# Decoder layer with self-attention, cross-attention and routed low-rank feed-forward

A Trainium2 kernel in raw Bass, and a series of changes to it. Each change is traced through the code, then its result is given.

The kernel runs self-attention over groups of five batches (`over_groups`), with one step per head group and batch, and then cross-attention and a feed-forward block with routed low-rank additions, again group by group. SP loads rows and weights by DMA; ACT and DVE split operands into a high half and the remainder as a low half, and PE forms each split product from three matmuls. All PSUM work shares the eight banks of `ps`, and SBUF is cut out of one tensor `mem`. The twenty pieces of `B_PIECES`, the split weights of the second part, are staged in two slots of `stage_b` and split beside the last self-attention group and the first cross-attention. Each engine runs its own stream, ordered by the counting semaphores in `s` and `c`, whose targets are computed from group, step and tile numbers.

## The inputs

The reference program's inputs, by name, type and shape:

~~~text
x: float32 [32, 100, 512]
ctx_512: float32 [32, 361, 128]
L0_attn_wq: float32 [512, 16, 128]
L0_attn_wk: float32 [512, 16, 128]
L0_attn_wv: float32 [512, 16, 128]
L0_attn_wo: float32 [16, 128, 512]
L0_attn_q_scale: float32 [128]
L0_attn_k_scale: float32 [128]
L0_xattn_Wq: float32 [512, 512]
L0_xattn_Wkv_expand: float32 [1024, 128]
L0_xattn_Wout: float32 [512, 512]
L0_ffn_Wg: float32 [1408, 512]
L0_ffn_Wu: float32 [1408, 512]
L0_ffn_Wd: float32 [512, 1408]
L0_ffn_Wr: float32 [8, 512]
L0_ffn_Ag: float32 [8, 16, 512]
L0_ffn_Bg: float32 [8, 1408, 16]
L0_ffn_Au: float32 [8, 16, 512]
L0_ffn_Bu: float32 [8, 1408, 16]
L0_ffn_Ad: float32 [8, 16, 1408]
L0_ffn_Bd: float32 [8, 512, 16]
~~~

## The kernel

This version passes the check below. Parts that the changes do not touch are left out, as marked.

~~~python
from contextlib import ExitStack
import numpy as np
import concourse.bass as bass
from concourse import mybir
ALU = mybir.AluOpType
ACT = mybir.ActivationFunctionType
AX = mybir.AxisListType
F32 = mybir.dt.float32
F16 = mybir.dt.float16
BF16 = mybir.dt.bfloat16
P = 128
S = 100
E = 512
KC = E // P
H = 16
D = 128
HG = 4
NHG = H // HG
GB = 5
X_SCALE = 16.0
W_SCALE = 64.0
V_SCALE = 8.0
F = 1408
FC = F // P
NE = 8
R = 16
L = 128
CD = E // H
CV_SCALE = 32.0
H_SCALE = 8.0
LORA = 2.0
BLOCK = KC * 4 * HG * D
MEM = 53200
def tiles_of(nb):
    n = -(-nb * S // P)
    assert nb * S % n == 0
    return n, nb * S // n
# ... lines 38 to 41 left out
def first_tiles(nb, count, ahead):
    nt, tm = tiles_of(nb)
    return [Tile(count + t, 0, t, tm, ahead) for t in range(nt)]
# ... lines 45 to 61 left out
def decoder_layer(nc, x, wq, wk, wv, wo, q_scale, k_scale, ctxT_in, cwq, cwkv_in, cwo, wg, wu, wd,
                  ag, au, ad, bg, bu, bd, wr, x1, out):
    NB = x.shape[0] // S
    FULL, REST = NB // GB, NB % GB
    NT, TM = tiles_of(GB)
    GS = GB * S
    with ExitStack() as ctx:
        def sb(name, shape, dt):
            return ctx.enter_context(nc.sbuf_tensor(name, shape, dt))
        def sem(name):
            return ctx.enter_context(nc.semaphore(name))
        mem = sb("mem", [P, MEM], F32)
        class Cut:
            def __init__(self, at):
                self.at = at
# ... lines 77 to 177 left out
        rt = {n: cut([NT, NE]) for n in ("l", "p", "a", "b")}
        col = {n: cut([NT]) for n in ("m", "d", "r", "w1", "w2")}
        sel = cut([4, NT, NE])
        ps = ctx.enter_context(nc.psum_tensor("ps", [P, 8, 512], F32))
        ps_qk, ps_T = ps[:, 0:2, :], ps[:, 2:4, :]
        ps_vw, ps_s, ps_pT, ps_o = (ps[:, b, :] for b in range(4, 8))
        names = ("ident0 ident half scales wld0 wld1 wld2 wld3 wld4 wld5 whi wlo qkl qks "
                 "xin xres bst mv var rstd xn lnT xhi xlo "
                 "xTc qkp raw sq ss ms rr qkn qkT qTe kTe vp ve s mx sub exp den rden norm pTp pTe "
                 "o ohi olo w add x1")
        s = {n: sem("s_" + n) for n in names.split()}
        names = ("wld0 wld1 whi wlo wkv mask rank y yn_in ctx out bst mv var rstd yn lnT lnhi lnlo "
                 "qp qpe ck cke v ve sc mx sub exp den rden norm pT pTe pv ohi olo w x2 "
                 "rl top rexp chain spread mT mTe a am ahi alo base gb sg0 ub lora gs us sgs "
                 "h hhi hlo ad dt dsum dhi dlo yp add moved")
        c = {n: sem("c_" + n) for n in names.split()}
        block = ctx.enter_context(nc.Block())
        N_STEP, N_QK = NHG * GB, NHG * NT
        STATS_AT, NORM_AT, TURN_AT = N_STEP - 11, N_STEP - 10, (N_STEP - 8, N_STEP - 7)
        def turned_at(n, nxt):
            return [t for t in range(tiles_of(nxt)[0]) if n == TURN_AT[t // 2]] if nxt else []
        def over_groups(eng, group):
            with eng.Fori(0, FULL - 1) as g:
                group(g, GB, GB)
            group(FULL - 1, GB, REST)
            if REST:
                group(FULL, REST, 0)
        LN_STATS_CHUNK, LN_ROWS_CHUNK = FC - 5, FC - 4
        OUT_PIECES = NT * (FC + 1)
        OUT_AT, OUT_AFTER = {}, (5, 7)
        for nb in (GB, REST):
            n = (OUT_PIECES - sum(OUT_AFTER)) // (nb + 1) // 6
            OUT_AT[nb] = [[0, 0, 0, 0, 6 * n]] + [[n, n, n, n, 2 * n]] * (nb - 1) + [[n, n, n, 0, 3 * n]]
            assert sum(map(sum, OUT_AT[nb])) + sum(OUT_AFTER) == OUT_PIECES
        def out_tiles_at(b, nb, last_nb):
            done = [sum(map(sum, OUT_AT[nb][:n])) // (FC + 1) for n in (max(b - 1, 0), b)]
            return range(*done) if last_nb else range(0)
        QP_BANKS = (0, 1, 4, 5)
# ... lines 216 to 220 left out
        LAST = NHG - 1
        PIECES = ([(m, hg) for hg in range(LAST) for m in range(3)]
                  + [(3, hg) for hg in range(LAST)] + [(m, LAST) for m in range(4)])
        N_STAGED = 4 * LAST
        SPLIT_AT = (6, 8, 10, 12, 14)
# ... lines 226 to 230 left out
        B_PIECES = []
        def flat(ap):
            return ap if len(ap.shape) == 2 else ap.rearrange("p a b -> p (a b)")
        def add_pieces(hi, lo, src, chunks, width):
            step = max(1, 2048 // width)
            src = src.rearrange("(c p) n -> p c n", p=P)
            for a in range(0, chunks, step):
                b = min(chunks, a + step)
                B_PIECES.append((flat(hi)[:, a * width:b * width], flat(lo)[:, a * width:b * width],
                                 src[:, a:b, :], (b - a), width))
        for args in ((cwq_hi, cwq_lo, cwq, KC, E), (cwo_hi, cwo_lo, cwo, KC, E),
                     (wr_hi, wr_lo, wr, KC, NE), (ag_hi, ag_lo, ag, KC, P),
                     (au_hi, au_lo, au, KC, P), (ad_hi, ad_lo, ad, FC, P),
                     (bg_hi, bg_lo, bg, 1, F), (bu_hi, bu_lo, bu, 1, F),
                     (wg_hi, wg_lo, wg, KC, F), (wu_hi, wu_lo, wu, KC, F),
                     (bd_hi, bd_lo, bd, 1, E), (wd_hi, wd_lo, wd, FC, E)):
            add_pieces(*args)
        assert len(B_PIECES) == 20
        B_FIRST = 6
        B_IN_A = 12
        def beside_step(n, nb, place, nxt):
            k, i = divmod(n - 1, nb)
            if nxt or n <= nb or n > 3 * nb or i > 1:
                return []
            return [6 * k - 6 + 3 * i + place]
        def beside_first(b):
            return range(len(B_PIECES))[B_IN_A + 2 * b:B_IN_A + 2 * b + 2]
        def block_of(n):
            return next(k for k, (pieces, _) in enumerate(block_ends) if n < pieces)
        LINKS = 18
        def piece(m, hg, hi):
            if m < 3:
                return (wqkv_hi if hi else wqkv_lo)[hg][:, :, m, :]
            return (wo_hi if hi else wo_lo)[hg][:, :, :]
        @block.sync
        def _(sp):
            def rows_of(dram, t0, nb):
                nt, tm = tiles_of(nb)
                return dram[bass.ds(t0, nt * tm), :].rearrange("(t p) e -> p t e", p=tm)
            def load(buffer, src, nb, signal):
                nt, tm = tiles_of(nb)
                sp.dma_start(buffer[0:tm, 0:nt, :], src).then_inc(s[signal], 16)
            def keys_of(b0, nb, skip=0):
                return ctxT_in[skip:, :, 0:S][bass.ds(b0, nb), :, :].rearrange("b l k -> l b k")
            def load_rows(buffer, src, nb, signal):
                nt, tm = tiles_of(nb)
                sp.dma_start(buffer[0:tm, 0:nt, :], src).then_inc(c[signal], 16)
            def load_keys(src, nb):
                sp.dma_start(ctxT[:, 0:nb * S].rearrange("l (b k) -> l b k", b=nb),
                             src).then_inc(c["ctx"], 16)
            def load_pieces(first, last, group_start=0):
                for n in range(first, last):
                    _, _, src, chunks, width = B_PIECES[n]
                    if n >= 2:
                        sp.wait_ge(c["wlo"], n - 1)
                    if n == 3:
                        sp.wait_ge(s["w"], group_start + tiles_of(REST or GB)[0])
                        sp.dma_start(cwkv[:, :], cwkv_in).then_inc(c["wkv"], 16)
                    sp.dma_start(stage_b[:, n % 2, 0:chunks * width].rearrange(
                        "p (c n) -> p c n", c=chunks), src).then_inc(c[f"wld{n % 2}"], 16)
            def group(g, nb, nxt):
                nt, tm = tiles_of(nb)
                t0 = sp.snap(g * GS) if nxt == GB else g * GS
                ahead = rows_of(x[GS:, :], t0, nxt) if nxt else None
                if nxt:
                    sp.wait_ge(s["lnT"], g * NT + nt)
                    load(xin, ahead, nxt, "xin")
                else:
                    sp.wait_ge(s["xTc"], 2 * g + 2)
                    load_pieces(0, B_IN_A, g * N_QK)
                    sp.wait_ge(s["w"], g * N_QK + 3 * nt)
                    load_rows(yn, rows_of(x1, 0, GB), GB, "yn_in")
                    load_keys(keys_of(0, GB), GB)
                sp.wait_ge(s["add"], g * N_QK + NHG * nt)
                b0 = sp.snap(g * GB) if nxt == GB else g * GB
                sp.dma_start(rows_of(x1, b0 * S, nb), xres[0:tm, 0:nt, :]).then_inc(s["x1"], 16)
                sp.wait_ge(s["x1"], g * 16 + 16)
                if nxt:
                    load(xres, ahead, nxt, "xres")
            load(xin, rows_of(x, 0, GB), GB, "xin")
            sp.dma_start(qks[:, 0:1], q_scale).then_inc(s["scales"], 16)
            sp.dma_start(qks[:, 1:2], k_scale).then_inc(s["scales"], 16)
            for n, (m, hg) in enumerate(PIECES):
                if 4 <= n < N_STAGED:
                    sp.wait_ge(s["wlo"], n - 3)
                elif n >= N_STAGED + 2:
                    sp.wait_ge(s["wlo"], n - 1)
                elif n == N_STAGED + 1:
                    sp.wait_ge(s["lnT"], NT)
                src = (w_src[m][:, :, hg * 512:(hg + 1) * 512] if m < 3
                       else wo_src[:, hg * HG:(hg + 1) * HG, :])
                stage, slot, _ = stage_of(n)
                sp.dma_start(stage, src).then_inc(s[f"wld{slot}"], 16)
            sp.wait_ge(s["wlo"], len(PIECES))
            load(xres, rows_of(x, 0, GB), GB, "xres")
            over_groups(sp, group)
# ... lines 327 to 348 left out
        def _(pool):
# ... lines 350 to 382 left out
            def group(g, nb, nxt):
                proj, _, _ = attention_plan(nb, nxt)
                b_step, b_qk, steps = g * N_STEP, g * N_QK, NHG * nb
                for n in range(steps):
                    for tile in (proj[n - 1] if n else []):
                        if nb > tiles_of(nb)[0]:
                            rms_power(b_qk, tile)
                    if n + 1 < steps or nxt:
                        norm(b_step, n + 1)
                    if nb == tiles_of(nb)[0]:
                        for tile in proj[n]:
                            rms_power(b_qk, tile)
                    if nxt and n == STATS_AT:
                        ln_power(g + 1, nxt)
# ... lines 397 to 405 left out
            def layer(g, nb, nxt):
# ... lines 407 to 423 left out
                if nxt:
                    cross_attention(g + 1, nxt, nb)
            def cross_attention(g, nb, last_nb):
                nt, tm = tiles_of(nb)
                for b in range(nb):
                    for i in range(4):
                        pool.wait_ge(c["rden"], g * 4 * GB + 4 * b + i + 1)
                        pool.tensor_tensor(cprobs[0:S, i, :, :], cprobs[0:S, i, :, :],
                                           crden[0:S, i, :].unsqueeze(2).to_broadcast([S, HG, S]),
                                           ALU.mult).then_inc(c["norm"], 1)
                for t in range(nt):
                    power(t, t + 1, tm, g * (NT + 1) + t + 2)
                if last_nb:
                    pool.wait_ge(c["out"], g * 16)
                pool.wait_ge(c["x2"], g * NT + nt)
                pool.tensor_tensor(y[0:tm, 0:nt, :], yn[0:tm, 0:nt, :],
                                   one[0:tm, :].unsqueeze(2).to_broadcast([tm, nt, E]),
                                   ALU.mult).then_inc(c["moved"], 1)
# ... lines 442 to 445 left out
        def _(act):
            def split_hi(first, last):
                for n in range(first, last):
                    stage, slot, fills = stage_of(n)
                    act.wait_ge(s[f"wld{slot}"], 16 * fills)
                    if n == N_STAGED:
                        act.wait_ge(s["wlo"], N_STAGED)
                    act.activation(piece(*PIECES[n], True), stage, ACT.Copy,
                                   scale=W_SCALE).then_inc(s["whi"], 1)
            def split_b_hi(n):
                hi, _, _, chunks, width = B_PIECES[n]
                act.wait_ge(c[f"wld{n % 2}"], 16 * (n // 2 + 1))
                if n in (0, 6, 12, 16):
                    act.wait_ge(s["w"], (FULL - (not REST)) * N_QK
                                + (block_of(n) + 1) * tiles_of(REST or GB)[0])
                act.activation(hi, stage_b[:, n % 2, 0:chunks * width], ACT.Copy,
                               scale=W_SCALE).then_inc(c["whi"], 1)
            def rows_hi(b_t, t, tm):
                act.wait_ge(s["lnT"], b_t + t + 1)
                act.activation(xTn_hi[:, :, t * tm:(t + 1) * tm],
                               ps_T[:, t % 2, 0:KC * tm].rearrange("p (c t) -> p c t", c=KC),
                               ACT.Copy).then_inc(s["xhi"], 1)
            def take_raw(b_qk, tile):
                u, tm = tile.count, tile.tm
                src = ps_qk[0:tm, :, :].rearrange("p a (h d) -> p (a h) d", d=D)
                act.wait_ge(s["qkp"], b_qk + u + 1)
                if u:
                    act.wait_ge(s["ss"], b_qk + u)
                act.activation(sq[0:tm, :, :], src, ACT.Square).then_inc(s["sq"], 1)
                if u >= 2:
                    act.wait_ge(s["qkT"], b_qk + u - 1)
                act.activation(qk[0:tm, u % 2, :, :], src, ACT.Copy).then_inc(s["raw"], 1)
            def take_qT(b_qk, tile):
                act.wait_ge(s["qkT"], b_qk + tile.count + 1)
                act.activation(qkT[:, 0, :, tile.cols],
                               ps_T[:, 0, 0:HG * tile.tm].rearrange("p (h t) -> p h t", h=HG),
                               ACT.Copy, scale=qks[:, 2:3]).then_inc(s["qTe"], 1)
            def exponentials(b_step, n):
                act.wait_ge(s["sub"], b_step + n + 1)
                act.activation(probs[0:S, n % 2, :, :], probs[0:S, n % 2, :, :],
                               ACT.Exp).then_inc(s["exp"], 1)
            def take_v(b_step, n):
                act.wait_ge(s["vp"], b_step + n + 1)
                if n >= 2:
                    act.wait_ge(s["o"], b_step + n - 1)
                act.activation(v[0:S, n % 2, :], ps_vw[0:S, :], ACT.Copy,
                               scale=V_SCALE / (X_SCALE * W_SCALE)).then_inc(s["ve"], 1)
            def group(g, nb, nxt):
                proj, turn, _ = attention_plan(nb, nxt)
                b_step, b_qk, steps = g * N_STEP, g * N_QK, NHG * nb
                for n in range(steps):
                    b = n % nb
                    act.wait_ge(s["pTp"], b_step + n + 1)
                    if n:
                        act.wait_ge(s["o"], b_step + n)
                    act.activation(pT[0:S, :, :], ps_pT[0:S, 0:HG * S].rearrange(
                        "p (h t) -> p h t", h=HG), ACT.Copy).then_inc(s["pTe"], 1)
                    if n + 1 < steps or nxt:
                        exponentials(b_step, n + 1)
                        take_v(b_step, n + 1)
                    for t in turned_at(n, nxt):
                        rows_hi(g * NT + NT, t, tiles_of(nxt)[1])
                    for n_b in beside_step(n, nb, 0, nxt):
                        split_b_hi(n_b)
                    act.wait_ge(s["o"], b_step + n + 1)
                    act.activation(oT_hi[:, :, b * S:(b + 1) * S],
                                   ps_o[:, 0:HG * S].rearrange("p (h t) -> p h t", h=HG),
                                   ACT.Copy).then_inc(s["ohi"], 1)
                    for n_b in beside_step(n, nb, 1, nxt):
                        split_b_hi(n_b)
                    for tile in proj[n]:
                        take_raw(b_qk, tile)
                    for tile in turn[n]:
                        take_qT(b_qk, tile)
                    for n_b in beside_step(n, nb, 2, nxt):
                        split_b_hi(n_b)
            for t in range(NT):
                rows_hi(0, t, TM)
            split_hi(0, SPLIT_AT[0])
            tiles = first_tiles(GB, 0, True)
            for tile in tiles:
                take_raw(0, tile)
                if tile.t:
                    take_qT(0, tiles[tile.t - 1])
                split_hi(SPLIT_AT[tile.t], SPLIT_AT[tile.t + 1])
            take_qT(0, tiles[-1])
            exponentials(0, 0)
            take_v(0, 0)
            split_hi(SPLIT_AT[-1], len(PIECES))
            over_groups(act, group)
            def row_hi(count, t, tm, bank):
                act.wait_ge(c["lnT"], count + t + 1)
                act.activation(yT_hi[:, :, t * tm:(t + 1) * tm],
                               ps[:, bank, 0:KC * tm].rearrange("p (c t) -> p c t", c=KC),
                               ACT.Copy).then_inc(c["lnhi"], 1)
            def cross_attention(g, nb, last_nb):
                nt, tm = tiles_of(nb)
                gs = nb * S
                for t in range(nt):
                    row_hi(g * 2 * NT, t, tm, t % 2)
                for b in range(nb):
                    act.wait_ge(c["v"], g * GB + b + 1)
                    act.activation(cv[0:S, b, :], ps[0:S, 2 + b % 2, :], ACT.Copy,
                                   scale=CV_SCALE).then_inc(c["ve"], 1)
                if last_nb:
                    act.wait_ge(c["dsum"], g)
                    act.activation(d_hi[:, 0:last_nb * S], tmp[:, 0, 0:last_nb * S],
                                   ACT.Copy).then_inc(c["dhi"], 1)
                for m in range(KC):
                    act.wait_ge(c["qp"], g * KC + m + 1)
                    act.activation(qpT[:, m, 0:gs], ps[:, QP_BANKS[m], 0:gs], ACT.Copy,
                                   scale=float(CD) ** -0.5 / (X_SCALE * W_SCALE)
                                   ).then_inc(c["qpe"], 1)
                for b in range(nb + 1):
                    for i in range(4):
                        if b:
                            r = 4 * (b - 1) + i
                            act.wait_ge(c["pT"], g * 4 * GB + r + 1)
                            if r >= 2:
                                act.wait_ge(c["pv"], g * 4 * GB + r - 1)
                            act.activation(cpT[0:S, r % 2, :, :],
                                           ps[0:S, 4 + i % 2, 0:HG * S].rearrange(
                                               "p (h t) -> p h t", h=HG),
                                           ACT.Copy).then_inc(c["pTe"], 1)
                        if b < nb:
                            act.wait_ge(c["sub"], g * 4 * GB + 4 * b + i + 1)
                            act.activation(cprobs[0:S, i, :, :], cprobs[0:S, i, :, :],
                                           ACT.Exp).then_inc(c["exp"], 1)
                    for n in (beside_first(b) if not last_nb else []):
                        split_b_hi(n)
                    if b:
                        act.wait_ge(c["pv"], g * 4 * GB + 4 * b)
                        act.activation(coT_hi[:, :, (b - 1) * S:b * S],
                                       ps[:, 6, 0:KC * S].rearrange("p (c t) -> p c t", c=KC),
                                       ACT.Copy).then_inc(c["ohi"], 1)
                for t in range(nt):
                    row_hi(g * 2 * NT + nt, t, tm, t)
            def layer(g, nb, nxt):
# ... lines 584 to 588 left out
                for k in range(4):
                    act.wait_ge(c["mT"], g * 4 + k + 1)
                    act.activation(msk[:, k, 0:gs], ps[:, 2 + k % 2, 0:gs],
                                   ACT.Copy).then_inc(c["mTe"], 1)
                for i in range(4):
                    act.wait_ge(c["am"], g * 4 + i + 1)
                    act.activation(am_hi[:, i, 0:gs], tmp[:, i, 0:gs], ACT.Copy).then_inc(c["ahi"], 1)
                def half_h(i, jj):
                    act.wait_ge(c["h"], g * 3 * FC + 3 * jj + i + 1)
                    if i and jj:
                        act.wait_ge(c["ad"], g * FC + jj)
                    act.activation(hb_hi[:, jj, 0:gs] if i == 0 else hs_hi[:, i - 1, 0:gs],
                                   hh[:, i, 0:gs], ACT.Copy).then_inc(c["hhi"], 1)
                for j in range(FC):
                    act.wait_ge(c["base"], g * 2 * FC + 2 * j + 1)
                    if j:
                        act.wait_ge(c["gs"], g * 2 * FC + 2 * j)
                    act.activation(gb[:, 0:gs], ps[:, 0, 0:gs], ACT.Copy).then_inc(c["gb"], 1)
                    if j:
                        act.wait_ge(c["h"], g * 3 * FC + 3 * (j - 1) + 1)
# ... lines 609 to 633 left out
        def _(dve):
# ... lines 635 to 640 left out
            def split_b_lo(n):
                hi, lo, _, chunks, width = B_PIECES[n]
                dve.wait_ge(c["whi"], n + 1)
                dve.scalar_tensor_tensor(out=lo, in0=stage_b[:, n % 2, 0:chunks * width],
                                         scalar=W_SCALE, in1=hi, op0=ALU.mult,
                                         op1=ALU.subtract).then_inc(c["wlo"], 1)
# ... lines 647 to 665 left out
            def rows_lo(b_t, t, tm):
                dve.wait_ge(s["xhi"], b_t + t + 1)
                dve.tensor_tensor(xTn_lo[:, :, t * tm:(t + 1) * tm],
                                  ps_T[:, t % 2, 0:KC * tm].rearrange("p (c t) -> p c t", c=KC),
                                  xTn_hi[:, :, t * tm:(t + 1) * tm],
                                  ALU.subtract).then_inc(s["xlo"], 1)
            def next_rows(b_t, nb):
                cols = slice(0, nb * S)
                dve.wait_ge(s["xlo"], b_t + tiles_of(nb)[0])
                dve.tensor_copy(xT_hi[:, :, cols], xTn_hi[:, :, cols]).then_inc(s["xTc"], 1)
                dve.tensor_copy(xT_lo[:, :, cols], xTn_lo[:, :, cols]).then_inc(s["xTc"], 1)
# ... lines 677 to 684 left out
            def scale_qk(b_qk, tile):
                u, i, tm = tile.count, tile.count % 2, tile.tm
                dve.wait_ge(s["rr"], b_qk + u + 1)
                dve.wait_ge(s["raw"], b_qk + u + 1)
                dve.tensor_tensor(qk[0:tm, i, :, :], qk[0:tm, i, :, :],
                                  rr[0:tm, i, :].unsqueeze(2).to_broadcast([tm, 2 * HG, D]),
                                  ALU.mult).then_inc(s["qkn"], 1)
            def take_kT(b_qk, tile):
                dve.wait_ge(s["qkT"], b_qk + tile.count + 1)
                dve.tensor_copy(qkT[:, 1, :, tile.cols],
                                ps_T[:, 1, 0:HG * tile.tm].rearrange("p (h t) -> p h t", h=HG)
                                ).then_inc(s["kTe"], 1)
# ... lines 697 to 706 left out
            def inverse_sum(b_step, n):
                dve.wait_ge(s["exp"], b_step + n + 1)
                dve.tensor_reduce(den[0:S, :], probs[0:S, n % 2, :, :], AX.X,
                                  ALU.add).then_inc(s["den"], 1)
                if n:
                    dve.wait_ge(s["norm"], b_step + n)
                dve.wait_ge(s["den"], b_step + n + 1)
                dve.reciprocal(rden[0:S, :], den[0:S, :]).then_inc(s["rden"], 1)
# ... lines 715 to 732 left out
            def norm_row(out_rows, t, tm, rstd_count):
                _, mv, _, rstd = stats
                dve.wait_ge(c["rstd"], rstd_count)
                dve.tensor_scalar(out_rows[0:tm, t, :], yn[0:tm, t, :], mv[0:tm, t, 0:1],
                                  rstd[0:tm, t:t + 1], ALU.subtract, ALU.mult).then_inc(c["yn"], 1)
            def row_lo(count, t, tm, bank):
                dve.wait_ge(c["lnhi"], count + t + 1)
                dve.tensor_tensor(yT_lo[:, :, t * tm:(t + 1) * tm],
                                  ps[:, bank, 0:KC * tm].rearrange("p (c t) -> p c t", c=KC),
                                  yT_hi[:, :, t * tm:(t + 1) * tm], ALU.subtract).then_inc(c["lnlo"], 1)
            def first_stats(g, nb):
                nt, tm = tiles_of(nb)
                dve.wait_ge(c["yn_in"], g * 16 + 16)
                row_stats(g * 2 * NT, 0, nt, tm)
            def first_rows(g, nb):
                nt, tm = tiles_of(nb)
                for t in range(nt):
                    norm_row(yn, t, tm, g * (NT + 1) + 1)
            def group(g, nb, nxt):
# ... lines 752 to 754 left out
                for n in range(steps):
# ... lines 756 to 762 left out
                    for tile in ready:
                        mean_square(b_qk, tile)
                    if n + 1 < steps or nxt:
                        inverse_sum(b_step, n + 1)
                    for tile in ready:
                        scale_qk(b_qk, tile)
                    for t in turned_at(n, nxt):
                        rows_lo(g * NT + NT, t, tiles_of(nxt)[1])
                    for n_b in beside_step(n, nb, 0, nxt):
                        split_b_lo(n_b)
                    b = n % nb
                    dve.wait_ge(s["ohi"], b_step + n + 1)
                    dve.tensor_tensor(oT_lo[:, :, b * S:(b + 1) * S],
                                      ps_o[:, 0:HG * S].rearrange("p (h t) -> p h t", h=HG),
                                      oT_hi[:, :, b * S:(b + 1) * S],
                                      ALU.subtract).then_inc(s["olo"], 1)
                    for n_b in beside_step(n, nb, 1, nxt):
                        split_b_lo(n_b)
# ... lines 781 to 787 left out
                        ln_rows(g + 1, nxt)
                    if nxt and n == steps - 2:
                        dve.wait_ge(s["vp"], b_step + steps)
                        next_rows(g * NT + NT, nxt)
                    for tile in turn[n]:
                        take_kT(b_qk, tile)
                    for n_b in beside_step(n, nb, 2, nxt):
                        split_b_lo(n_b)
                if not nxt:
                    first_stats(0, GB)
                    first_rows(0, GB)
                for w in wo_at[steps - 1]:
                    add_wo(b_qk, w, w % nt, tm)
# ... lines 801 to 804 left out
            next_rows(0, GB)
            dve.wait_ge(s["scales"], 32)
            dve.tensor_tensor(qks[:, 2:3], qks[:, 0:1], qks[:, 1:2], ALU.mult).then_inc(s["qks"], 1)
            split_lo(0, SPLIT_AT[0])
            tiles = first_tiles(GB, 0, True)
# ... lines 810 to 820 left out
            def add_out(g, t, tm):
                if t == 0:
                    dve.wait_ge(c["moved"], g + 1)
                dve.wait_ge(c["yp"], g * NT + t + 1)
                dve.scalar_tensor_tensor(out=y[0:tm, t, :], in0=ps[0:tm, 7, :],
                                         scalar=1 / (H_SCALE * W_SCALE), in1=y[0:tm, t, :],
                                         op0=ALU.mult, op1=ALU.add).then_inc(c["add"], 1)
            def sum_down(g, gs):
                dve.wait_ge(c["ad"], g * FC + FC)
                for i in range(2):
                    dve.scalar_tensor_tensor(out=tmp[:, i, 0:gs], in0=ps[:, 6 + i, 0:gs],
                                             scalar=LORA / W_SCALE, in1=msk[:, 2 + i, 0:gs],
                                             op0=ALU.mult, op1=ALU.mult).then_inc(c["dt"], 1)
                dve.wait_ge(c["dt"], g * 2 + 2)
                dve.tensor_tensor(tmp[:, 0, 0:gs], tmp[:, 0, 0:gs], tmp[:, 1, 0:gs],
                                  ALU.add).then_inc(c["dsum"], 1)
                dve.wait_ge(c["dhi"], g + 1)
                dve.tensor_tensor(d_lo[:, 0:gs], tmp[:, 0, 0:gs], d_hi[:, 0:gs],
                                  ALU.subtract).then_inc(c["dlo"], 1)
            def cross_attention(g, nb, last_nb):
# ... lines 841 to 868 left out
                def sum_probs(b, i):
                    n = g * 4 * GB + 4 * b + i
                    dve.wait_ge(c["exp"], n + 1)
                    dve.tensor_reduce(cden[0:S, i, :], cprobs[0:S, i, :, :], AX.X,
                                      ALU.add).then_inc(c["den"], 1)
                    dve.wait_ge(c["den"], n + 1)
                    dve.reciprocal(crden[0:S, i, :], cden[0:S, i, :]).then_inc(c["rden"], 1)
                def add_residual(t):
                    dve.wait_ge(c["w"], g * NT + t + 1)
                    dve.scalar_tensor_tensor(out=yn[0:tm, t, :], in0=ps[0:tm, t, :],
                                             scalar=1 / (CV_SCALE * W_SCALE), in1=yn[0:tm, t, :],
                                             op0=ALU.mult, op1=ALU.add).then_inc(c["x2"], 1)
                    dve.wait_ge(c["x2"], g * NT + t + 1)
                    row_stats(g * 2 * NT + nt + t, t, t + 1, tm)
                def norm(t):
                    norm_row(nrm, t, tm, g * (NT + 1) + t + 2)
                early = early_tiles(nb)
                for b in range(nb + 1):
                    for t in out_tiles_at(b, nb, last_nb):
                        add_out(g - 1, t, tiles_of(last_nb)[1])
                    if b < nb:
                        for i in range(4):
                            shift_scores(b, i)
                            if i:
                                sum_probs(b, i - 1)
                        sum_probs(b, 3)
                        for n in (beside_first(b) if not last_nb else []):
                            split_b_lo(n)
                    else:
                        dve.wait_ge(c["y"], g * 16 + 16)
                        for k, t in enumerate(early):
                            add_residual(t)
                            if k == 1:
                                norm(early[0])
# ... lines 903 to 919 left out
            def layer(g, nb, nxt):
# ... lines 921 to 928 left out
                def wide(name):
                    return col[name][0:tm, 0:nt].unsqueeze(2).to_broadcast([tm, nt, NE])
# ... lines 931 to 966 left out
                def lo_h(i, j):
                    dve.wait_ge(c["hhi"], g * 3 * FC + 3 * j + i + 1)
                    hi = hb_hi[:, j, 0:gs] if i == 0 else hs_hi[:, i - 1, 0:gs]
                    lo = hb_lo[:, j, 0:gs] if i == 0 else hs_lo[:, i - 1, 0:gs]
                    dve.tensor_tensor(lo, hh[:, i, 0:gs], hi, ALU.subtract).then_inc(c["hlo"], 1)
                for j in range(FC):
                    if j:
                        lo_h(1, j - 1)
                        lo_h(2, j - 1)
                    for i in (1, 2):
# ... lines 977 to 980 left out
                        dve.tensor_tensor(gate[:, i, 0:gs], ps[:, 2 * i, 0:gs], gb[:, 0:gs],
                                          ALU.add).then_inc(c["gs"], 1)
                        dve.wait_ge(c["ub"], g * FC + j + 1)
                        dve.scalar_tensor_tensor(out=up[:, i - 1, 0:gs], in0=ps[:, 2 * i + 1, 0:gs],
                                                 scalar=H_SCALE / (X_SCALE * W_SCALE),
                                                 in1=ub[:, 0:gs], op0=ALU.mult,
                                                 op1=ALU.add).then_inc(c["us"], 1)
                        if i == 1:
                            lo_h(0, j)
# ... lines 990 to 995 left out
                if nxt:
                    cross_attention(g + 1, nxt, nb)
                else:
                    sum_down(g, gs)
                    for t in range(nt):
                        add_out(g, t, tm)
            cross_attention(0, GB, 0)
            over_groups(dve, layer)
        @block.tensor
        def _(pe):
            pe.wait_ge(s["ident"], 1)
            def three(out_ap, pairs, first=True):
                mm = None
                for i, (ah, al, bh, bl) in enumerate(pairs):
                    pe.matmul(out_ap, ah, bh, start=(i == 0), stop=False)
                    pe.matmul(out_ap, ah, bl, start=False, stop=False)
                    mm = pe.matmul(out_ap, al, bh, start=False, stop=(i == len(pairs) - 1))
                return mm
            def turn_rows(b_t, t, tm, b_qk=0, turned=0):
                pe.wait_ge(s["xn"], b_t + t + 1)
                if turned:
                    pe.wait_ge(s["qTe"], b_qk + turned)
                    pe.wait_ge(s["kTe"], b_qk + turned)
                if t >= 2:
                    pe.wait_ge(s["xlo"], b_t + t - 1)
                for c_ in range(KC):
                    mm = pe.transpose(ps_T[:, t % 2, c_ * tm:(c_ + 1) * tm],
                                      xin[0:tm, t, c_ * P:(c_ + 1) * P], ident[0:tm, 0:tm])
                mm.then_inc(s["lnT"], 1)
            def project_qk(b_qk, b_t, tile):
                u, tm = tile.count, tile.tm
                hi, lo = (xTn_hi, xTn_lo) if tile.ahead else (xT_hi, xT_lo)
                if tile.ahead:
                    pe.wait_ge(s["xlo"], b_t + tile.t + 1)
                if u:
                    pe.wait_ge(s["raw"], b_qk + u)
                for m in range(2):
                    mm = three(ps_qk[0:tm, m, :], [
                        (hi[:, e, tile.cols], lo[:, e, tile.cols],
                         wqkv_hi[tile.hg][:, e, m, :], wqkv_lo[tile.hg][:, e, m, :])
                        for e in range(KC)])
                mm.then_inc(s["qkp"], 1)
            def turn_qk(b_qk, tile):
                u, tm = tile.count, tile.tm
                pe.wait_ge(s["qkn"], b_qk + u + 1)
                if u:
                    pe.wait_ge(s["qTe"], b_qk + u)
                    pe.wait_ge(s["kTe"], b_qk + u)
                for m in range(2):
                    for h in range(HG):
                        mm = pe.transpose(ps_T[:, m, h * tm:(h + 1) * tm],
                                          qk[0:tm, u % 2, m * HG + h, :], ident[0:tm, 0:tm])
                mm.then_inc(s["qkT"], 1)
# ... lines 1049 to 1058 left out
            def project_v(b_step, n, hg, b):
                three(ps_vw[0:S, :], [
                    (xT_hi[:, e, b * S:(b + 1) * S], xT_lo[:, e, b * S:(b + 1) * S],
                     wqkv_hi[hg][:, e, 2, :],
                     wqkv_lo[hg][:, e, 2, :])
                    for e in range(KC)]).then_inc(s["vp"], 1)
            def group(g, nb, nxt):
                nt, tm = tiles_of(nb)
                proj, turn, wo_at = attention_plan(nb, nxt)
                b_step, b_qk, steps = g * N_STEP, g * N_QK, NHG * nb
                added = turned = rows = 0
                def turn_tiles(n):
                    nonlocal turned
                    for tile in turn[n]:
                        if nxt and n >= TURN_AT[0]:
                            pe.wait_ge(s["xlo"], g * NT + NT + rows)
                        turn_qk(b_qk, tile)
                        turned = tile.count + 1
                for n in range(steps):
                    hg, b = (n + 1) // nb, (n + 1) % nb
                    own = n + 1 < steps
                    if own:
                        scores(b_step, b_qk, n + 1, nb, b, hg * nt + -(-S * (b + 1) // tm) - 1)
                    elif nxt:
                        scores(b_step, b_qk, steps, nxt, 0, N_QK)
# ... lines 1084 to 1090 left out
                    if own or nxt:
                        pe.wait_ge(s["ve"], b_step + n + 1)
                        if added:
                            pe.wait_ge(s["add"], b_qk + added)
                        if own:
                            project_v(b_step, n + 1, hg, b)
                        else:
                            pe.wait_ge(s["xTc"], g * 2 + 4)
                            project_v(b_step, n + 1, 0, 0)
                    for t in turned_at(n, nxt):
                        turn_rows(g * NT + NT, t, tiles_of(nxt)[1], b_qk, turned)
                        rows = t + 1
                    pe.wait_ge(s["pTe"], b_step + n + 1)
                    pe.wait_ge(s["ve"], b_step + n + 1)
                    if n:
                        pe.wait_ge(s["olo"], b_step + n)
                    for h in range(HG):
                        mm = pe.matmul(ps_o[:, h * S:(h + 1) * S],
                                       v[0:S, n % 2, h * D:(h + 1) * D],
                                       pT[0:S, h, :], start=True, stop=True)
                    mm.then_inc(s["o"], 1)
                    for tile in proj[n]:
                        project_qk(b_qk, g * NT + NT, tile)
                    late = (own or nxt) and (nb == nt or not proj[n])
                    if not late:
                        turn_tiles(n)
                    for w in wo_at[n]:
                        h_, t = w // nt, w % nt
                        b_last = -(-(t + 1) * tm // S) - 1
                        pe.wait_ge(s["olo"], b_step + h_ * nb + b_last + 1)
                        pe.wait_ge(s["ve"], b_step + n + 1 + (own or nxt > 0))
                        if w:
                            pe.wait_ge(s["add"], b_qk + w)
                        three(ps_vw[0:tm, :], [
                            (oT_hi[:, h, t * tm:(t + 1) * tm], oT_lo[:, h, t * tm:(t + 1) * tm],
                             wo_hi[h_][:, h, :], wo_lo[h_][:, h, :])
                            for h in range(HG)]).then_inc(s["w"], 1)
                        added += 1
                        if late:
                            turn_tiles(n)
                            late = False
                    if late:
                        turn_tiles(n)
                if nxt:
                    pe.wait_ge(s["add"], b_qk + NHG * nt)
            for t in range(NT):
                turn_rows(0, t, TM)
            pe.wait_ge(s["wlo"], 2)
            tiles = first_tiles(GB, 0, True)
            for tile in tiles:
# ... lines 1141 to 1144 left out
            scores(0, 0, 0, GB, 0, 0)
            pe.wait_ge(s["xTc"], 2)
            pe.wait_ge(s["wlo"], 3)
            project_v(0, 0, 0, 0)
            pe.wait_ge(s["wlo"], len(PIECES))
            over_groups(pe, group)
            pe.wait_ge(s["add"], (FULL - (not REST)) * N_QK
                       + NHG * tiles_of(REST or GB)[0])
            pe.wait_ge(c["wlo"], B_FIRST)
            pe.wait_ge(c["wkv"], 16)
            pe.wait_ge(c["mask"], 5)
            pe.wait_ge(c["rank"], NE)
            def turn_row(count, src, t, tm, bank):
                pe.wait_ge(c["yn"], count + t + 1)
                for e in range(KC):
                    mm = pe.transpose(ps[:, bank, e * tm:(e + 1) * tm],
                                      src[0:tm, t, e * P:(e + 1) * P], ident[0:tm, 0:tm])
                mm.then_inc(c["lnT"], 1)
            def wide(out_ap, w_hi, w_lo, a, b, gs):
                return three(out_ap, [(w_hi[:, e, a:b], w_lo[:, e, a:b],
                                       yT_hi[:, e, 0:gs], yT_lo[:, e, 0:gs]) for e in range(KC)])
            def project_out(g, piece, tm):
# ... lines 1167 to 1170 left out
                elif j == 0:
                    pe.wait_ge(c["add"], g * NT + t)
                h_hi, h_lo, w_hi, w_lo = ((hb_hi[:, j, a:b], hb_lo[:, j, a:b], wd_hi[:, j, :],
                                           wd_lo[:, j, :]) if j < FC else
# ... lines 1175 to 1343 left out
def kernel(x, ctx_512, L0_attn_wq, L0_attn_wk, L0_attn_wv, L0_attn_wo, L0_attn_q_scale,
# ... lines 1345 to 1348 left out
    def rows(w):
        return np.asarray(w).reshape(-1, np.asarray(w).shape[-1])
    B = x.shape[0]
# ... lines 1352 to 1376 left out
    args = [nc.dram_tensor(f"in_{n}", a.shape, F32, kind="ExternalInput").ap()
            for n, a in laid.items()]
    args.append(nc.dram_tensor("x1", (B * S, E), F32, kind="Internal").ap())
    args.append(nc.dram_tensor("out", (B * S, E), F32, kind="ExternalOutput").ap())
# ... lines 1381 to 1384 left out
~~~

## The check

Each version is built for the chip and then run in the instruction-level simulator with its race detector on. The run must end, and the outputs must be finite and agree with the reference within bounds. A version can fail by a data race (a PSUM bank conflict among them), a semaphore race, a deadlock, NaN or inf, wrong values, a read of memory that it has not written, or a refusal by the build. The simulator fills memory that was never written with NaN and refuses most reads of bytes that still belong to an earlier tile.

## Change 1, to the kernel above

~~~diff
--- before.py
+++ after.py
@@ -181,7 +181,7 @@
         ps = ctx.enter_context(nc.psum_tensor("ps", [P, 8, 512], F32))
         ps_qk, ps_T = ps[:, 0:2, :], ps[:, 2:4, :]
         ps_vw, ps_s, ps_pT, ps_o = (ps[:, b, :] for b in range(4, 8))
-        names = ("ident0 ident half scales wld0 wld1 wld2 wld3 wld4 wld5 whi wlo qkl qks "
+        names = ("ident0 ident half scales wld0 wld1 wld2 wld3 wld4 wld5 whi wlo qks "
                  "xin xres bst mv var rstd xn lnT xhi xlo "
                  "xTc qkp raw sq ss ms rr qkn qkT qTe kTe vp ve s mx sub exp den rden norm pTp pTe "
                  "o ohi olo w add x1")
@@ -193,6 +193,7 @@
         c = {n: sem("c_" + n) for n in names.split()}
         block = ctx.enter_context(nc.Block())
         N_STEP, N_QK = NHG * GB, NHG * NT
+        LAST_QK, LAST_NT = (FULL if REST else FULL - 1) * N_QK, tiles_of(REST or GB)[0]
         STATS_AT, NORM_AT, TURN_AT = N_STEP - 11, N_STEP - 10, (N_STEP - 8, N_STEP - 7)
         def turned_at(n, nxt):
             return [t for t in range(tiles_of(nxt)[0]) if n == TURN_AT[t // 2]] if nxt else []
@@ -246,8 +247,8 @@
                      (bd_hi, bd_lo, bd, 1, E), (wd_hi, wd_lo, wd, FC, E)):
             add_pieces(*args)
         assert len(B_PIECES) == 20
-        B_FIRST = 6
-        B_IN_A = 12
+        B_FIRST = block_ends[0][0]
+        B_IN_A = block_ends[1][0]
         def beside_step(n, nb, place, nxt):
             k, i = divmod(n - 1, nb)
             if nxt or n <= nb or n > 3 * nb or i > 1:
@@ -278,13 +279,13 @@
             def load_keys(src, nb):
                 sp.dma_start(ctxT[:, 0:nb * S].rearrange("l (b k) -> l b k", b=nb),
                              src).then_inc(c["ctx"], 16)
-            def load_pieces(first, last, group_start=0):
+            def load_pieces(first, last):
                 for n in range(first, last):
                     _, _, src, chunks, width = B_PIECES[n]
                     if n >= 2:
                         sp.wait_ge(c["wlo"], n - 1)
                     if n == 3:
-                        sp.wait_ge(s["w"], group_start + tiles_of(REST or GB)[0])
+                        sp.wait_ge(s["w"], LAST_QK + LAST_NT)
                         sp.dma_start(cwkv[:, :], cwkv_in).then_inc(c["wkv"], 16)
                     sp.dma_start(stage_b[:, n % 2, 0:chunks * width].rearrange(
                         "p (c n) -> p c n", c=chunks), src).then_inc(c[f"wld{n % 2}"], 16)
@@ -297,7 +298,7 @@
                     load(xin, ahead, nxt, "xin")
                 else:
                     sp.wait_ge(s["xTc"], 2 * g + 2)
-                    load_pieces(0, B_IN_A, g * N_QK)
+                    load_pieces(0, B_IN_A)
                     sp.wait_ge(s["w"], g * N_QK + 3 * nt)
                     load_rows(yn, rows_of(x1, 0, GB), GB, "yn_in")
                     load_keys(keys_of(0, GB), GB)
@@ -455,9 +456,8 @@
             def split_b_hi(n):
                 hi, _, _, chunks, width = B_PIECES[n]
                 act.wait_ge(c[f"wld{n % 2}"], 16 * (n // 2 + 1))
-                if n in (0, 6, 12, 16):
-                    act.wait_ge(s["w"], (FULL - (not REST)) * N_QK
-                                + (block_of(n) + 1) * tiles_of(REST or GB)[0])
+                if n == 0 or block_of(n) > block_of(n - 1):
+                    act.wait_ge(s["w"], LAST_QK + (block_of(n) + 1) * LAST_NT)
                 act.activation(hi, stage_b[:, n % 2, 0:chunks * width], ACT.Copy,
                                scale=W_SCALE).then_inc(c["whi"], 1)
             def rows_hi(b_t, t, tm):
@@ -522,6 +522,7 @@
             for t in range(NT):
                 rows_hi(0, t, TM)
             split_hi(0, SPLIT_AT[0])
+            act.wait_ge(s["qks"], 1)
             tiles = first_tiles(GB, 0, True)
             for tile in tiles:
                 take_raw(0, tile)
@@ -1004,7 +1005,7 @@
         @block.tensor
         def _(pe):
             pe.wait_ge(s["ident"], 1)
-            def three(out_ap, pairs, first=True):
+            def three(out_ap, pairs):
                 mm = None
                 for i, (ah, al, bh, bl) in enumerate(pairs):
                     pe.matmul(out_ap, ah, bh, start=(i == 0), stop=False)
@@ -1018,9 +1019,9 @@
                     pe.wait_ge(s["kTe"], b_qk + turned)
                 if t >= 2:
                     pe.wait_ge(s["xlo"], b_t + t - 1)
-                for c_ in range(KC):
-                    mm = pe.transpose(ps_T[:, t % 2, c_ * tm:(c_ + 1) * tm],
-                                      xin[0:tm, t, c_ * P:(c_ + 1) * P], ident[0:tm, 0:tm])
+                for e in range(KC):
+                    mm = pe.transpose(ps_T[:, t % 2, e * tm:(e + 1) * tm],
+                                      xin[0:tm, t, e * P:(e + 1) * P], ident[0:tm, 0:tm])
                 mm.then_inc(s["lnT"], 1)
             def project_qk(b_qk, b_t, tile):
                 u, tm = tile.count, tile.tm
@@ -1115,15 +1116,15 @@
                     if not late:
                         turn_tiles(n)
                     for w in wo_at[n]:
-                        h_, t = w // nt, w % nt
+                        w_hg, t = w // nt, w % nt
                         b_last = -(-(t + 1) * tm // S) - 1
-                        pe.wait_ge(s["olo"], b_step + h_ * nb + b_last + 1)
+                        pe.wait_ge(s["olo"], b_step + w_hg * nb + b_last + 1)
                         pe.wait_ge(s["ve"], b_step + n + 1 + (own or nxt > 0))
                         if w:
                             pe.wait_ge(s["add"], b_qk + w)
                         three(ps_vw[0:tm, :], [
                             (oT_hi[:, h, t * tm:(t + 1) * tm], oT_lo[:, h, t * tm:(t + 1) * tm],
-                             wo_hi[h_][:, h, :], wo_lo[h_][:, h, :])
+                             wo_hi[w_hg][:, h, :], wo_lo[w_hg][:, h, :])
                             for h in range(HG)]).then_inc(s["w"], 1)
                         added += 1
                         if late:
@@ -1148,8 +1149,7 @@
             project_v(0, 0, 0, 0)
             pe.wait_ge(s["wlo"], len(PIECES))
             over_groups(pe, group)
-            pe.wait_ge(s["add"], (FULL - (not REST)) * N_QK
-                       + NHG * tiles_of(REST or GB)[0])
+            pe.wait_ge(s["add"], LAST_QK + NHG * LAST_NT)
             pe.wait_ge(c["wlo"], B_FIRST)
             pe.wait_ge(c["wkv"], 16)
             pe.wait_ge(c["mask"], 5)
~~~

The change drops the `qkl` semaphore, derives piece counts and wait targets from `block_ends`, `LAST_QK` and `LAST_NT`, renames locals, and adds an ACT wait on `s["qks"]` ahead of the first tiles. Two things are to be checked: whether DVE reaches its `qks` increment without needing work ACT issues after that wait, and whether `block_ends` yields the counts and block starts that the literals gave.

Ahead of `act.wait_ge(s["qks"], 1)` ACT issues `rows_hi` for four row tiles and `split_hi(0, SPLIT_AT[0])`, pieces 0 to 5. DVE's increment needs `next_rows(0, GB)`, so `s["xlo"]` at 4, which `rows_lo` raises on ACT's `s["xhi"]`, and `s["scales"]` at 32 from two DMAs that SP issues before any weight. ACT's share stands before the wait. SP also holds piece 4 until `s["wlo"]` is 1, and `split_lo(0, SPLIT_AT[0])` follows the `qks` product on DVE, so the wait closes no circle.

The kernel above passes and waits for `block_of(n) + 1` blocks only at 0, 6, 12 and 16, and ACT splits upwards, so pieces 0 to 5 share block 0 and 6 to 11 share one block. `BLOCK` is 8192 columns. Twelve pieces hold 15008, too many for one block, and thirteen hold 16416, past two. The ends are therefore 6 and 12, and `beside_step` hands out 0 to 11.

Pieces from 12 on are split behind `c["lnT"]`, after PE's `s["add"]` wait, when `s["w"]` is complete. `LAST_QK` equals `g * N_QK` of the last group.

Verdict: it passes the check.

Result: the version passed the check.

## Change 2, on top of change 1

~~~diff
--- before.py
+++ after.py
@@ -456,8 +456,9 @@
             def split_b_hi(n):
                 hi, _, _, chunks, width = B_PIECES[n]
                 act.wait_ge(c[f"wld{n % 2}"], 16 * (n // 2 + 1))
-                if n == 0 or block_of(n) > block_of(n - 1):
-                    act.wait_ge(s["w"], LAST_QK + (block_of(n) + 1) * LAST_NT)
+                if n in (0, 6, 12, 16):
+                    act.wait_ge(s["w"], (FULL - (not REST)) * N_QK
+                                + (block_of(n) + 1) * tiles_of(REST or GB)[0])
                 act.activation(hi, stage_b[:, n % 2, 0:chunks * width], ACT.Copy,
                                scale=W_SCALE).then_inc(c["whi"], 1)
             def rows_hi(b_t, t, tm):
@@ -522,7 +523,6 @@
             for t in range(NT):
                 rows_hi(0, t, TM)
             split_hi(0, SPLIT_AT[0])
-            act.wait_ge(s["qks"], 1)
             tiles = first_tiles(GB, 0, True)
             for tile in tiles:
                 take_raw(0, tile)
~~~

The change puts the literal piece numbers and spelled-out target back into the `s["w"]` wait of `split_b_hi`, and removes ACT's wait on `s["qks"]` before the first tiles. Two things are to be checked: whether the remaining waits order `take_qT`'s read of `qks[:, 2:3]` after DVE's write, and whether (0, 6, 12, 16) and the target match the starts in `block_ends` and `LAST_QK`, `LAST_NT`.

`take_qT` reads `qks[:, 2:3]` as its scale after `act.wait_ge(s["qkT"], ...)`. PE raises `s["qkT"]` in `turn_qk` after `s["qkn"]`, which DVE raises in `scale_qk` after `s["raw"]`. ACT raises `s["raw"]` only after `s["qkp"]`, and PE's first `project_qk` stands behind `pe.wait_ge(s["wlo"], 2)`. On DVE the `qks` product is directly followed by `split_lo(0, SPLIT_AT[0])`. The Trainium skill's PSUM page gives VectorE a strict FIFO queue, so the product precedes the two `s["wlo"]` increments and, through that chain, every `take_qT`.

`(FULL - (not REST)) * N_QK` is `FULL * N_QK` with a rest and `(FULL - 1) * N_QK` without, which is `LAST_QK`; `tiles_of(REST or GB)[0]` is `LAST_NT`. `add_pieces` yields six single pieces, then one each for `bg` and `bu`, four for `wg`, four for `wu`, one for `bd` and three for `wd`. The boundaries 6 and 12 are the numbers the kernel above prints for `B_FIRST` and `B_IN_A`, names that now hold `block_ends[0][0]` and `block_ends[1][0]`.

Pieces 12 and 16 are reached behind `c["lnT"]`, which follows PE's full `s["add"]` wait, so their targets are already met.

Verdict: it passes the check.

Result: the version passed the check.

## Change 3, to the kernel above

~~~diff
--- before.py
+++ after.py
@@ -503,8 +503,6 @@
                     if n + 1 < steps or nxt:
                         exponentials(b_step, n + 1)
                         take_v(b_step, n + 1)
-                    for t in turned_at(n, nxt):
-                        rows_hi(g * NT + NT, t, tiles_of(nxt)[1])
                     for n_b in beside_step(n, nb, 0, nxt):
                         split_b_hi(n_b)
                     act.wait_ge(s["o"], b_step + n + 1)
@@ -517,6 +515,8 @@
                         take_raw(b_qk, tile)
                     for tile in turn[n]:
                         take_qT(b_qk, tile)
+                    for t in turned_at(n, nxt):
+                        rows_hi(g * NT + NT, t, tiles_of(nxt)[1])
                     for n_b in beside_step(n, nb, 2, nxt):
                         split_b_hi(n_b)
             for t in range(NT):
@@ -766,8 +766,6 @@
                         inverse_sum(b_step, n + 1)
                     for tile in ready:
                         scale_qk(b_qk, tile)
-                    for t in turned_at(n, nxt):
-                        rows_lo(g * NT + NT, t, tiles_of(nxt)[1])
                     for n_b in beside_step(n, nb, 0, nxt):
                         split_b_lo(n_b)
                     b = n % nb
@@ -791,6 +789,8 @@
                         next_rows(g * NT + NT, nxt)
                     for tile in turn[n]:
                         take_kT(b_qk, tile)
+                    for t in turned_at(n, nxt):
+                        rows_lo(g * NT + NT, t, tiles_of(nxt)[1])
                     for n_b in beside_step(n, nb, 2, nxt):
                         split_b_lo(n_b)
                 if not nxt:
@@ -892,8 +892,6 @@
                             if i:
                                 sum_probs(b, i - 1)
                         sum_probs(b, 3)
-                        for n in (beside_first(b) if not last_nb else []):
-                            split_b_lo(n)
                     else:
                         dve.wait_ge(c["y"], g * 16 + 16)
                         for k, t in enumerate(early):
@@ -999,11 +997,14 @@
                     sum_down(g, gs)
                     for t in range(nt):
                         add_out(g, t, tm)
+            first_stats(0, GB)
+            first_rows(0, GB)
             cross_attention(0, GB, 0)
             over_groups(dve, layer)
         @block.tensor
         def _(pe):
             pe.wait_ge(s["ident"], 1)
+            pe.wait_ge(s["wlo"], len(PIECES))
             def three(out_ap, pairs, first=True):
                 mm = None
                 for i, (ah, al, bh, bl) in enumerate(pairs):
@@ -1068,12 +1069,15 @@
                 b_step, b_qk, steps = g * N_STEP, g * N_QK, NHG * nb
                 added = turned = rows = 0
                 def turn_tiles(n):
-                    nonlocal turned
+                    nonlocal turned, rows
                     for tile in turn[n]:
-                        if nxt and n >= TURN_AT[0]:
+                        if nxt and n > TURN_AT[0]:
                             pe.wait_ge(s["xlo"], g * NT + NT + rows)
                         turn_qk(b_qk, tile)
                         turned = tile.count + 1
+                    for t in turned_at(n, nxt):
+                        turn_rows(g * NT + NT, t, tiles_of(nxt)[1], b_qk, turned)
+                        rows = t + 1
                 for n in range(steps):
                     hg, b = (n + 1) // nb, (n + 1) % nb
                     own = n + 1 < steps
@@ -1097,9 +1101,6 @@
                         else:
                             pe.wait_ge(s["xTc"], g * 2 + 4)
                             project_v(b_step, n + 1, 0, 0)
-                    for t in turned_at(n, nxt):
-                        turn_rows(g * NT + NT, t, tiles_of(nxt)[1], b_qk, turned)
-                        rows = t + 1
                     pe.wait_ge(s["pTe"], b_step + n + 1)
                     pe.wait_ge(s["ve"], b_step + n + 1)
                     if n:
@@ -1111,7 +1112,7 @@
                     mm.then_inc(s["o"], 1)
                     for tile in proj[n]:
                         project_qk(b_qk, g * NT + NT, tile)
-                    late = (own or nxt) and (nb == nt or not proj[n])
+                    late = own and (nb == nt or not proj[n])
                     if not late:
                         turn_tiles(n)
                     for w in wo_at[n]:
@@ -1126,9 +1127,6 @@
                              wo_hi[h_][:, h, :], wo_lo[h_][:, h, :])
                             for h in range(HG)]).then_inc(s["w"], 1)
                         added += 1
-                        if late:
-                            turn_tiles(n)
-                            late = False
                     if late:
                         turn_tiles(n)
                 if nxt:
~~~

The change moves the next group's row turns later, drops DVE's `beside_first` splits, repeats `first_stats` and `first_rows`, and makes PE wait for every `s["wlo"]` at its start. Two things are to be checked: whether `s["wlo"]` can reach `len(PIECES)` before PE raises `s["lnT"]` or `s["qkp"]`, and whether every `B_PIECES` low half is written and `c["wlo"]` raised for its waiters.

`PIECES` has 9 + 3 + 4 = 16 entries, so `pe.wait_ge(s["wlo"], len(PIECES))` asks for 16 before PE's first `turn_rows`. ACT's loop of `rows_hi(0, t, TM)` waits for `s["lnT"]` at 1, which `turn_rows` raises, and `split_hi(0, SPLIT_AT[0])` stands behind that loop. DVE reaches `split_lo` only after `next_rows(0, GB)`, which needs `s["xlo"]` at 4; `rows_lo` raises it on ACT's `s["xhi"]`. So `s["wlo"]` stays at 0: PE waits for DVE, DVE for ACT, and ACT for PE. SP joins the circle at piece 4, which needs `s["wlo"]` at 1, and piece 13 would need `s["lnT"]` at `NT`, 4. `s["qkp"]` lies behind the same PE wait.

DVE's `split_b_lo` now runs only from `beside_step`, pieces 0 to 11, so `c["wlo"]` ends at 12. `load_pieces` asks for `n - 1`, 13 for piece 14, while ACT still splits piece 14 through `beside_first` and would park on `c["wld0"]`. That second fault needs cross-attention, which follows every self-attention group; the deadlock comes before PE's first transpose.

Verdict: it deadlocks.

Result: the version deadlocked.

~~~text
DeadlockException: Deadlock detected!
simulate(): machine quiescent with 34 timeline(s) still parked — deadlock:
  core 0 I-1265: parked on SemWait { wait: SyncWait { sync_type: semaphore, id: 121, ant_name: Some("s_lnT"), wait_mode: sem_ge_imm, wait_value: Some(1), wait_reg: None }, receive_overhead_ns: 8 }
  core 0 I-1267: parked on DeviceAcquire { device: Engine { engine: Activation, component: WAIT_STAGE }, role: OTHER, parts: DeviceParts { mask: 65535, mode: 0 } }
  core 0 I-1269: parked on DeviceAcquire { device: Engine { engine: Activation, component: WAIT_STAGE }, role: OTHER, parts: DeviceParts { mask: 65535, mode: 0 } }
  core 0 I-1271: parked on DeviceAcquire { device: Engine { engine: Activation, component: WAIT_STAGE }, role: OTHER, parts: DeviceParts { mask: 65535, mode: 0 } }
[cut]
~~~
